# A change to a kernel

A Trainium2 kernel in Tile for eight cores. Each change is traced through the code before it is run; then its result is given, and at the end why.

## The inputs

From the reference program:

~~~python
kernel_name = 'mk_adaln_d1_jaxref_r4_22f9aa'
~~~

The reference program's inputs, by name, type and shape, before any split over the cores:

~~~text
L0_attn_x: bfloat16 [2, 1024, 512]
L0_attn_Wq: bfloat16 [512, 512]
L0_attn_Wk: bfloat16 [32, 512]
L0_attn_Wv: bfloat16 [32, 512]
L0_attn_Wo: bfloat16 [512, 512]
L0_attn_w_pre: bfloat16 [512]
L0_attn_w_qn: bfloat16 [32]
L0_attn_w_kn: bfloat16 [32]
L0_ffn_router_weight: bfloat16 [64, 512]
L0_ffn_e_bias: bfloat16 [64]
L0_ffn_w_gate: bfloat16 [64, 512, 176]
L0_ffn_w_up: bfloat16 [64, 512, 176]
L0_ffn_w_down: bfloat16 [64, 176, 512]
L0_ffn_sh_gate: bfloat16 [512, 176]
L0_ffn_sh_up: bfloat16 [512, 176]
L0_ffn_sh_down: bfloat16 [176, 512]
L0_c: bfloat16 [2, 512]
L0_wmod: bfloat16 [512, 3072]
~~~

## The kernel

This version passes the check below. Parts that the changes do not touch are left out, as marked.

~~~python
import numpy as np
import ml_dtypes
import concourse.bass as bass
from concourse import mybir
from concourse.libnrt import CoreAddress
from concourse.replica_groups import get_dma_mask_from_physical, logical_to_physical_core_id
BF = mybir.dt.bfloat16
F16 = mybir.dt.float16
F32 = mybir.dt.float32
I32 = mybir.dt.int32
AF = mybir.ActivationFunctionType
ALU = mybir.AluOpType
AX = mybir.AxisListType
GROUPS = [list(range(8))]
SYNC = mybir.DependencyInfo(mybir.DependencyClass.Sync, mybir.DependencyReason.DATA)
def input_shard_spec():
    return {
        "L0_attn_x": ("core_a", None, None),
        "L0_c": ("core_a", None),
        "L0_ffn_w_gate": (("core_a", "core_b", "hbm"), None, None),
        "L0_ffn_w_up": (("core_a", "core_b", "hbm"), None, None),
        "L0_ffn_w_down": (("core_a", "core_b", "hbm"), None, None),
    }
def _consts():
    p = np.arange(128)
    j, i2 = p // 16, p % 16
    eye = np.eye(128)
    blk = (p[:, None] // 32 == p[None, :] // 32) * 1.0
    l1 = (j[:, None] < j[None, :]) / 16.0
    bd = (j[:, None] == j[None, :]) / 16.0
    l2 = ((j[:, None] == j[None, :]) & (i2[:, None] < i2[None, :])) / 16.0
    ones = np.ones((128, 128))
    cb = np.concatenate([eye, blk, ones], 1).astype(ml_dtypes.bfloat16)
    cb2 = np.concatenate([l1, bd, l2, ones / 16.0, eye / 16.0, 256.0 * eye], 1).astype(ml_dtypes.bfloat16)
    sel = np.zeros((128, 8, 128))
    for bl in range(8):
        for a in range(16):
            sel[a * 8 + np.arange(8), bl, bl * 16 + a] = 1.0
    rid = np.zeros((128, 2, 4, 2))
    for r in range(4):
        for b in range(2):
            for m in range(2):
                rid[:, b, r, m] = (4 * b + r) * 256 + 2 * p + m + 1
    ridx = np.repeat(rid.reshape(128, 16, 1), 8, 2)
    dm = (p[:, None] % 8 == np.arange(8)[None, :]) * 1.0
    c16 = np.concatenate([sel.reshape(128, 1024), ridx.reshape(128, 128), dm], 1).astype(np.float16)
    c32 = eye.astype(np.float32)
    d = np.arange(32)
    inv = 1.0 / 10000.0 ** (np.arange(0, 32, 2, dtype=np.float32) / 32)
    o = np.arange(256)
    rope = np.zeros((4, 128, 2, 256), np.float32)
    mask = np.zeros((4, 4, 32, 160))
    c = np.arange(32)
    tq = np.zeros((4, 128, 2), np.float32)
    for r in range(4):
        tok = 128 * (o // 32) + 32 * r + o % 32
        ang = (tok[None, :].astype(np.float32) * inv[d % 16][:, None]).astype(np.float32)
        sgn = np.where(d < 16, -1.0, 1.0)[:, None]
        rope[r, :, 0] = np.tile(np.cos(ang), (4, 1))
        rope[r, :, 1] = np.tile(np.sin(ang) * sgn, (4, 1))
        mask[r, :, 0, :128] = p // 32 > r
        mask[r, :, 1:, 32 * r:32 * r + 32] = np.eye(32)[1:]
        mask[r, :, :, 128:] = -30000.0 * (c[:, None] > c[None, :])
        mask[r, :, 0, 128:] = -30000.0
        tq[r] = tok.reshape(2, 128).T
    key = np.ascontiguousarray(np.broadcast_to(np.arange(1024.0, dtype=np.float32), (128, 1024)))
    return cb, cb2, c16, c32, rope.reshape(4, 128, 512), mask.reshape(4, 128, 160).astype(ml_dtypes.bfloat16), tq, key
def kernel(tc, ins, outs):
    nc = tc.nc
    x_d, c_d = ins["L0_attn_x"], ins["L0_c"]
    out = outs[0]
    cb_n, cb2_n, c16_n, c32_n, rope_n, mask_n, tq_n, key_n = _consts()
    cb_d = nc.inline_tensor(cb_n, "cst_bf")
    cb2_d = nc.inline_tensor(cb2_n, "cst_bf2")
    c16_d = nc.inline_tensor(c16_n, "cst_f16")
    c32_d = nc.inline_tensor(c32_n, "cst_f32")
    rope_d = nc.inline_tensor(rope_n, "cst_rope")
    mask_d = nc.inline_tensor(mask_n, "cst_mask")
    tq_d = nc.inline_tensor(tq_n, "cst_tq")
    key_d = nc.inline_tensor(key_n, "cst_key")
    hall = nc.dram_tensor("hall", [2048, 512], BF)
    paccs = [nc.dram_tensor("pacc%d" % a, [2048, 512], BF) for a in range(1)]
    rowd = nc.dram_tensor("rowd", [12, 128], BF)
    rowg = nc.dram_tensor("rowg", [2, 4, 128], F32)
    V, S, T, G, SY = nc.vector, nc.scalar, nc.tensor, nc.gpsimd, nc.sync
    pid = nc.partition_id()
    rr = pid % 4
    bb = pid // 4
    def after(inst, dep):
        tc.add_manual_dep(inst.ins, dep.ins.name, SYNC, reason="start after")
        return inst
    S.preload_act_table_set("natural_log_exp_and_others")
    with tc.sbuf_pool(name="cst", bufs=1) as cp, tc.sbuf_pool(name="main", bufs=1) as mp:
        def ctile(shape, dt, name):
            return cp.tile(shape, dt, name=name)
        x_sb = ctile([128, 2, 512], BF, "x_sb")
        cbt = ctile([128, 3, 128], BF, "cbt")
        cbt2 = ctile([128, 6, 128], BF, "cbt2")
        rows = ctile([10, 128], BF, "rows")
        wq_sb = ctile([128, 4, 512], BF, "wq_sb")
        wkv_sb = ctile([32, 2, 512], BF, "wkv_sb")
        rope = ctile([128, 2, 256], F32, "rope")
        msk = ctile([128, 160], BF, "msk")
        ident32 = ctile([128, 128], F32, "ident32")
        c16 = ctile([128, 1160], F16, "c16")
        wo_sb = ctile([128, 4, 512], BF, "wo_sb")
        wr_sb = ctile([64, 512], BF, "wr_sb")
# ... lines 108 to 113 left out
        shd = ctile([88, 2, 512], BF, "shd")
        kb = ctile([128, 8, 4, 32], BF, "kb")
        vsb = ctile([128, 8, 32], BF, "vsb")
        qT = ctile([128, 4, 256], BF, "qT")
        oT = ctile([128, 4, 2, 128], BF, "oT")
        osq = ctile([128, 4, 2, 128], BF, "osq")
        woT = ctile([128, 4, 512], BF, "woT")
        wrP = ctile([128, 4, 2, 64], F32, "wrP")
        CL = ctile([128, 2, 64], F32, "CL")
# ... lines 123 to 134 left out
        sbb, cbb = cbsb[:, 0, :], cbsb[:, 1, :]
        ident, blk, ones = cbt[:, 0, :], cbt[:, 1, :], cbt[:, 2, :]
        selm = c16[:, 0:1024].rearrange("p (a b) -> p a b", a=8)
        ridx = c16[:, 1024:1152]
        dmask = c16[:, 1152:1160]
        ENG = {mybir.EngineType.PE, mybir.EngineType.Activation, mybir.EngineType.DVE, mybir.EngineType.Pool}
        with tc.psum_pool(name="psS", bufs=3) as sp, tc.psum_pool(name="psO", bufs=1) as op_, tc.manual_schedule(engines=ENG):
          with tc.sbuf_pool(name="w1", bufs=1) as wp, tc.sbuf_pool(name="w2", bufs=3) as wa:
            wmod = wp.tile([128, 4, 3072], BF, name="wmod")
            wmod_v = ins["L0_wmod"][:, :].rearrange("(k p) n -> p k n", p=128)
            xv = x_d[0, :, :].rearrange("(j r i m) f -> j r i (m f)", r=4, i=16, m=2)
            S.dma_start(out=rows[0:4, :], in_=c_d[0, :].rearrange("(k p) -> k p", p=128))
            SY.dma_start(out=x_sb[:].rearrange("p m f -> p (m f)"), in_=xv[:, bass.ds(rr, 1), :, :].rearrange("j a i f -> j (a i) f"))
            S.dma_start(out=cbt[:].rearrange("p a b -> p (a b)"), in_=cb_d[:, :])
            G.dma_start(out=rows[8:9, :].rearrange("o (a d) -> o a d", a=4), in_=ins["L0_attn_w_qn"][:].unsqueeze(0).unsqueeze(0).broadcast_to([1, 4, 32]))
# ... lines 150 to 155 left out
            S.dma_start(out=wq_sb[:], in_=ins["L0_attn_Wq"][:, :].rearrange("(o p) n -> p o n", p=128))
            SY.dma_start(out=rope[:].rearrange("p a b -> p (a b)"), in_=rope_d[bass.ds(rr, 1), :, :].rearrange("a p f -> (a p) f"))
            SY.dma_start(out=msk[:], in_=mask_d[bass.ds(rr, 1), :, :].rearrange("a p f -> (a p) f"))
            SY.dma_start(out=wmod[:, :, 1024:3072], in_=wmod_v[:, :, 1024:3072])
            def S_():
                return sp.tile([128, 2, 512], F32, name="S")
            def Sb_():
                return sp.tile([128, 2, 1024], BF, name="S")
            def O_(shape, dt=F32):
                return op_.tile(shape, dt, name="O")
            def M_(shape, dt=F32):
                return op_.tile(shape, dt, name="M")
            wz = wp.tile([128, 512], BF, name="wz")
            V.memset(wz[:].bitcast(I32), 0)
            warm_ps = [O_([128, 512])]
            def warm(n, cols=512):
                for _ in range(n):
                    T.matmul(warm_ps[0][:, 0:cols], wz[:, 0:128], wz[:, 0:cols], start=True, stop=True)
            eps_ln = ctile([128, 1], F32, "eps_ln")
            eps_rms = ctile([128, 1], F32, "eps_rms")
            ones32 = wp.tile([128, 128], F32, name="ones32")
            zt = wp.tile([128, 2048], BF, name="zt")
# ... lines 178 to 181 left out
            rT_ps = M_([128, 4], BF)
            T.transpose(rT_ps[:], rows[0:4, :], ident[0:4, 0:4])
            kps = Sb_()
            kpv = kps[:, 0, 0:256].rearrange("p (a k d) -> p a k d", a=2, k=4)
            for k in range(4):
                for a in range(2):
                    T.transpose(kpv[:, a, k, :], wkv_sb[:, a, 128 * k:128 * k + 128], ident[0:32, 0:32])
            warm(5)
            rT = wp.tile([128, 10], F32, name="rT")
            sil = wp.tile([128, 4], F32, name="sil")
            sc = wp.tile([128, 4, 2], BF, name="sc")
            wkv = wp.tile([128, 2, 4, 32], BF, name="wkv")
            V.tensor_copy(rT[:, 0:4], rT_ps[:])
            S.activation(sil[:], rT[:, 0:4], AF.Exp, scale=-1.0)
            V.tensor_scalar(sil[:], sil[:], 1.0, None, ALU.add)
            V.reciprocal(sil[:], sil[:])
            V.tensor_tensor(sil[:], sil[:], rT[:, 0:4], ALU.mult)
            V.tensor_copy(sc[:, :, 0], sil[:])
# ... lines 200 to 202 left out
            wkT = wp.tile([128, 4, 2, 128], BF, name="wkT")
# ... lines 204 to 209 left out
            st = wp.tile([128, 2, 6], F32, name="st")
            mv = wp.tile([128, 2, 2], F32, name="mv")
            rs = wp.tile([128, 2], F32, name="rs")
            xn = wp.tile([128, 2, 512], BF, name="xn")
            for m in range(2):
                V.bn_stats(st[:, m, :], x_sb[:, m, :])
            for m in range(2):
                V.bn_aggr(mv[:, m, :], st[:, m, :])
            S.activation(rs[:], mv[:, :, 1], AF.Ln, bias=eps_ln[:])
            S.activation(rs[:], rs[:], AF.Exp, scale=-0.5)
            for m in range(2):
                V.tensor_scalar(xn[:, m, :], x_sb[:, m, :], mv[:, m, 0:1], rs[:, m:m + 1], ALU.subtract, ALU.mult)
            def modT_mm(ps, cols, ks=range(4)):
                n = len(cols)
                for k in ks:
                    for c_ in range(n):
                        T.matmul(ps[:, c_, :], wmod[:, k, cols[c_]:cols[c_] + 128], sc[:, k, :], start=(k == 0 and c_ == 0), stop=(k == 3 and c_ == n - 1))
# ... lines 227 to 229 left out
            wqT = wp.tile([128, 4, 512], BF, name="wqT")
            wqR = wp.tile([128, 4, 512], BF, name="wqR")
            wqp = Sb_()
            def wq_tr(kh):
                for kk in range(2):
                    for oc in range(4):
                        T.transpose(wqp[:, kh, 512 * kk + 128 * oc:512 * kk + 128 * oc + 128], wq_sb[:, oc, 128 * (2 * kh + kk):128 * (2 * kh + kk) + 128], ident)
            def wq_ev(kh):
                S.copy(wqT[:, 2 * kh:2 * kh + 2, :].rearrange("p a b -> p (a b)"), wqp[:, kh, :])
            def wq_rot(kh):
                s4 = wqT[:, 2 * kh:2 * kh + 2, :].rearrange("p k (a h d) -> p (k a) h d", a=16, h=2)
                r4 = wqR[:, 2 * kh:2 * kh + 2, :].rearrange("p k (a h d) -> p (k a) h d", a=16, h=2)
                V.tensor_copy(r4[:, :, 0, :], s4[:, :, 1, :])
                V.tensor_copy(r4[:, :, 1, :], s4[:, :, 0, :])
            wq_tr(0)
            wq_ev(0)
            hps = Sb_()
            hv = hps[:].rearrange("p b (k m t) -> p (b k) m t", k=4, m=2)
            hvk = lambda k: hps[:, k // 2, 512 * (k % 2):512 * (k % 2) + 256].rearrange("p (m t) -> p m t", m=2)
            for k in range(4):
                for m in range(2):
                    T.transpose(hvk(k)[:, m, :], xn[:, m, 128 * k:128 * k + 128], ident)
            modT_mm(mA, colsA, (2, 3))
            V.tensor_reduce(modc[:, 0:8], mA[:], AX.X, ALU.add)
            V.tensor_scalar(modc[:, 4:8], modc[:, 4:8], 1.0, None, ALU.add)
            wq_tr(1)
            h1T = wp.tile([128, 4, 128, 2], BF, name="h1T")
# ... lines 257 to 271 left out
            sqk = wp.tile([128, 256], BF, name="sqk")
# ... lines 273 to 275 left out
            rstk = wp.tile([128, 256], F32, name="rstk")
            S.activation(rstk[:], ssk[:], AF.Ln, scale=1.0 / 32, bias=eps_rms[:])
            S.activation(rstk[:], rstk[:], AF.Exp, scale=-0.5)
            t1k = wp.tile([128, 256], F32, name="t1k")
            t2k = wp.tile([128, 256], F32, name="t2k")
# ... lines 281 to 285 left out
            wkq = wp.tile([128, 1], F32, name="wkq")
# ... lines 287 to 289 left out
            kT = wp.tile([128, 256], BF, name="kT")
            vT = wp.tile([32, 256], BF, name="vT")
# ... lines 292 to 296 left out
            kall = wp.tile([128, 8, 256], BF, name="kall")
            vall = wp.tile([32, 8, 256], BF, name="vall")
            qst = {}
            def q_mm(pr):
                qp = S_()
                for rot in range(2):
                    for gi in range(2):
                        for k in range(4):
                            T.matmul(qp[:, rot, 256 * gi:256 * gi + 256], (wqR if rot else wqT)[:, k, 128 * (2 * pr + gi):128 * (2 * pr + gi) + 128], h1[:, k, :], start=(k == 0), stop=(k == 3))
                qst[pr] = qp
            def q_act(pr):
                qp = qst[pr]
                sq = wp.tile([128, 512], BF, name="sqq")
# ... lines 310 to 312 left out
                rst = wp.tile([128, 512], F32, name="rstq")
                S.activation(rst[:], ss[:], AF.Ln, scale=1.0 / 32, bias=eps_rms[:])
                S.activation(rst[:], rst[:], AF.Exp, scale=-0.5)
                t1 = wp.tile([128, 2, 256], F32, name="t1q")
                t2 = wp.tile([128, 2, 256], F32, name="t2q")
# ... lines 318 to 320 left out
            def q_fin(pr, t1, t2, rst, E):
                E.tensor_tensor(t1[:], t1[:], t2[:], ALU.add)
                E.tensor_tensor(qT[:, 2 * pr:2 * pr + 2, :], t1[:], rst[:].rearrange("p (g o) -> p g o", g=2), ALU.mult)
# ... lines 324 to 331 left out
            vb = wp.tile([32, 8, 4, 32], BF, name="vb")
# ... lines 333 to 346 left out
            PIECES = (((0, 0), (1, 256), (7, 480)), ((2, 0), (3, 192), (4, 352)), ((5, 0), (6, 96)))
            WID = (512, 480, 160)
            steps = [(g, u, hp) for g in range(4) for u in range(3) for hp in range(2)]
            S_t, P_t, O_t = {}, {}, {}
            def emit_S(i):
                g, u, hp = steps[i]
                st_ = S_t[i] = S_()
                last = len(PIECES[u]) - 1
                for q, (jx, off) in enumerate(PIECES[u]):
                    n = 256 - 32 * jx
                    for hh in range(2):
                        hs = slice(64 * hp + 32 * hh, 64 * hp + 32 * hh + 32)
                        T.matmul(st_[:, hh, off:off + n], kb[hs, jx].rearrange("p r i -> p (r i)"), qT[hs, g, 32 * jx:256], start=(q == 0), stop=False)
                    for hh in range(2):
                        hs = slice(64 * hp + 32 * hh, 64 * hp + 32 * hh + 32)
                        T.matmul(st_[:, hh, off:off + 32], msk[hs, 0:128], msk[hs, 128:160], start=False, stop=(q == last))
            def emit_exp(i):
                g, u, hp = steps[i]
                pt = P_t[i] = wa.tile([128, 2, 512], BF, name="P", bufs=4)
                S.activation(pt[:, :, 0:WID[u]], S_t[i][:, :, 0:WID[u]], AF.Exp)
            def emit_PV(s_):
                g, u, _ = steps[2 * s_]
                if u == 0:
                    O_t[g] = O_([128, 2, 256])
                O = O_t[g]
                for w_i in range(2):
                    for (jx, off) in PIECES[u]:
                        n = 256 - 32 * jx
                        for h in range(4):
                            lt = vsb[:, jx, :] if w_i == 0 else ones[:, 0:32]
                            T.matmul(O[32 * h:32 * h + 32, w_i, 32 * jx:256], lt, P_t[2 * s_ + h // 2][:, h % 2, off:off + n], start=(jx == 0 and w_i == 0), stop=(jx == 6 and w_i == 1))
            oc_t = {}
            def norm_copy(g):
                oc_t[g] = wa.tile([128, 2, 256], F32, name="ocp")
                V.tensor_copy(oc_t[g][:], O_t[g][:])
            def norm_rec(g, q0, q1):
                V.reciprocal(oc_t[g][:, 1, 64 * q0:64 * q1], oc_t[g][:, 1, 64 * q0:64 * q1])
            def norm_fin(g):
                V.tensor_tensor(oT[:, g].rearrange("p m t -> p t m"), oc_t[g][:, 0, :].rearrange("p (t m) -> p t m", m=2), oc_t[g][:, 1, :].rearrange("p (t m) -> p t m", m=2), ALU.mult)
                G.tensor_tensor(osq[:, g], oT[:, g], oT[:, g], ALU.mult)
            colsB = [1536 + 128 * i for i in range(8)]
            colsG = [1024 + 128 * i for i in range(4)] + [2560 + 128 * i for i in range(4)]
            sg = wp.tile([128, 8], F32, name="sg")
            rsb_ = wp.tile([8, 128], BF, name="rsb_")
            rsg_ = wp.tile([8, 128], F32, name="rsg_")
            rsi_ = wp.tile([8, 128], F32, name="rsi_")
            wqk = wp.tile([128, 2], F32, name="wqk")
            wabb = wp.tile([128, 1], BF, name="wabb")
            fl = wp.tile([1, 2], F32, name="fl")
            fi = wp.tile([1, 1], I32, name="fi")
            hold = {}
            def f_modb():
                hold["b"] = M_([128, 8, 2])
                modT_mm(hold["b"], colsB)
            def g_modb():
                V.tensor_reduce(modc[:, 8:16], hold["b"][:], AX.X, ALU.add)
                V.tensor_scalar(modc[:, 12:16], modc[:, 12:16], 1.0, None, ALU.add)
            def f_modg():
                hold["g"] = M_([128, 8, 2])
                modT_mm(hold["g"], colsG)
            def g_modg():
                V.tensor_reduce(modg[:], hold["g"][:], AX.X, ALU.add)
                V.tensor_scalar(sg[:], modg[:], 0.0, 2.0, ALU.is_ge, ALU.mult)
                V.scalar_tensor_tensor(modg[:], modg[:], -1.0, modg[:], ALU.mult, ALU.max)
                V.tensor_scalar(modg[:], modg[:], 0.25, None, ALU.max)
                V.scalar_tensor_tensor(modg[:], sg[:], -1.0, modg[:], ALU.add, ALU.mult)
                for oc in range(4):
                    G.tensor_scalar(wo_sb[:, oc, :], wo_sb[:, oc, :], modg[:, oc:oc + 1], None, ALU.mult)
            def f_rows():
                hold["r"] = M_([8, 2, 128])
                T.transpose(hold["r"][0:8, 0, :], modc[:, 8:16], ident32[:])
                T.transpose(hold["r"][0:8, 1, :], modg[:], ident32[:])
            def g_rows():
                V.tensor_copy(rsb_[:], hold["r"][0:8, 0, :])
                V.tensor_copy(rsg_[:], hold["r"][0:8, 1, :])
                SY.dma_start(out=rowd[0:8, :], in_=rsb_[:])
                V.reciprocal(rsi_[:], rsg_[:])
                SY.dma_start(out=rowg[0], in_=rsg_[4:8, :])
                SY.dma_start(out=rowg[1], in_=rsi_[4:8, :])
                SY.dma_start(out=cbsb[:].rearrange("p a f -> p (a f)"), in_=rowd[0:8, :].rearrange("a f -> (a f)").partition_broadcast(128))
                SY.dma_start(out=gbb[:].rearrange("p a f -> p (a f)"), in_=rowg[:, :, :].rearrange("s a f -> (s a f)").partition_broadcast(128))
            def f_wo(k):
                hold[k] = M_([128, 512], BF)
                for oc in range(4):
                    T.transpose(hold[k][:, 128 * oc:128 * oc + 128], wo_sb[:, oc, 128 * k:128 * k + 128], ident)
            def g_wo(k):
                V.tensor_scalar(woT[:, k, :], hold[k][:], wpre[:, k:k + 1], None, ALU.mult)
            def f_wr():
                hold["wr"] = M_([128, 4, 64], BF)
                for k in range(4):
                    T.transpose(hold["wr"][:, k, :], wr_sb[:, 128 * k:128 * k + 128], ident[0:64, 0:64])
            def g_wr():
                V.tensor_tensor(wrP[:, :, 0, :], hold["wr"][:], modc[:, 12:16].unsqueeze(2).broadcast_to([128, 4, 64]), ALU.mult)
                V.tensor_tensor(wrP[:, :, 1, :], hold["wr"][:], modc[:, 8:12].unsqueeze(2).broadcast_to([128, 4, 64]), ALU.mult)
            def f_cl():
                hold["cl"] = M_([128, 128])
                for k in range(4):
                    T.matmul(hold["cl"][:], ones32[:], wrP[:, k].rearrange("p a e -> p (a e)"), start=(k == 0), stop=(k == 3))
            def g_cl():
                V.tensor_copy(CL[:].rearrange("p a e -> p (a e)"), hold["cl"][:])
            def f_guard():
                hold["wab"] = M_([1, 128])
                T.matmul(hold["wab"][:], wabb[:], ident, start=True, stop=True)
            def g_guard():
                V.tensor_reduce(fl[:, 0:1], hold["wab"][:], AX.X, ALU.max)
                V.tensor_scalar(fl[:, 0:1], fl[:, 0:1], 60.0, None, ALU.is_le)
                V.tensor_copy(fi[:], fl[:, 0:1])
            vps2 = {}
            def f_v():
                vps2[0] = M_([128, 8, 32], BF)
                for jx in range(8):
                    T.transpose(vps2[0][:, jx, :], vb[:, jx].rearrange("p r i -> p (r i)"), ident[0:32, 0:32])
            fill = [(f_guard, g_guard), (f_modb, g_modb), (f_modg, g_modg), (f_rows, g_rows), (f_wr, g_wr), (f_cl, g_cl)]
            fill += [(lambda k=k: f_wo(k), lambda k=k: g_wo(k)) for k in range(4)]
            emit_S(0)
            emit_S(1)
            f_v()
            V.tensor_copy(vsb[:], vps2[0][:])
            V.scalar_tensor_tensor(wqk[:, 0:1], wkq[:], -1.0, wkq[:], ALU.mult, ALU.max)
            V.tensor_scalar(wabb[:], wqk[:, 0:1], 32.3, 1e30, ALU.mult, ALU.min)
            G.memset(ones32[:], 1.0)
            G.memset(cneg[:], -15.0 / 32)
# ... lines 469 to 480 left out
                    if i + 2 < 24:
                        emit_S(i + 2)
                    if i == 1:
                        q1 = q_act(1)
                        q_fin(1, *q1, G)
                emit_PV(s_)
                if pend is not None:
                    pend()
                    pend = None
                if 1 <= s_ <= 10:
                    fill[s_ - 1][0]()
                    pend = fill[s_ - 1][1]
                if g > 0:
                    norm_rec(g - 1, 0, 2) if u == 0 else norm_rec(g - 1, 2, 4) if u == 1 else norm_fin(g - 1)
                if u == 2 and g < 3:
                    norm_copy(g)
                if s_ == 0:
                    for pacc in paccs:
                        for q in range(4):
                            after(SY.dma_start(out=pacc[512 * q:512 * q + 512, :].rearrange("(p a) f -> p (a f)", p=128), in_=zt[:]), kcopy)
                    for e in range(8):
                        after(SY.dma_start(out=wg[:, e], in_=ins["L0_ffn_w_gate"][e, :, :].rearrange("(p k) i -> p k i", p=128)), kcopy)
                        after(SY.dma_start(out=wu[:, e], in_=ins["L0_ffn_w_up"][e, :, :].rearrange("(p k) i -> p k i", p=128)), kcopy)
                        after(SY.dma_start(out=wd[:, e], in_=ins["L0_ffn_w_down"][e, :, :].rearrange("(c p) n -> p c n", p=88)), kcopy)
            safe = nc.values_load(fi[:], min_val=0, max_val=1)
            rec = wp.tile([128, 256], F32, name="rec")
            S.activation(rec[:], O_t[3][:, 1, :], AF.Ln)
            S.activation(rec[:], rec[:], AF.Exp, scale=-1.0)
            V.tensor_tensor(oT[:, 3].rearrange("p m t -> p t m"), O_t[3][:, 0, :].rearrange("p (t m) -> p t m", m=2), rec[:].rearrange("p (t m) -> p t m", m=2), ALU.mult)
            V.tensor_tensor(osq[:, 3], oT[:, 3], oT[:, 3], ALU.mult)
            yps = S_()
            ssp = M_([128, 2])
            def wo_mm():
                for g in range(4):
                    for m in range(2):
                        T.matmul(yps[:, m, :], oT[:, g, m, :], woT[:, g, :], start=(g == 0), stop=(g == 3))
                for m in range(2):
                    for g in range(4):
                        T.matmul(ssp[:, m:m + 1], osq[:, g, m, :], ones[:, 0:1], start=(g == 0), stop=(g == 3))
            wo_mm()
            with tc.If(safe < 1):
                with tc.sbuf_pool(name="wf", bufs=1) as wf:
                    tq = wf.tile([128, 2], F32, name="tq", bufs=1)
                    key = wf.tile([128, 1024], F32, name="key", bufs=1)
                    SY.dma_start(out=tq[:], in_=tq_d[bass.ds(rr, 1), :, :].rearrange("a p f -> (a p) f"))
                    SY.dma_start(out=key[:], in_=key_d[:, :])
                    for mt in range(2):
                        neg = wf.tile([128, 1024], F32, name="neg")
                        V.tensor_scalar(neg[:], key[:], tq[:, mt:mt + 1], -1e30, ALU.is_gt, ALU.mult)
                        for g in range(4):
                            of = O_([128, 128])
                            for h in range(4):
                                hs = slice(32 * h, 32 * h + 32)
                                sps = S_()
                                for half in range(2):
                                    T.matmul(sps[:, half, :], qT[hs, g, 128 * mt:128 * mt + 128], kb[hs, 4 * half:4 * half + 4].rearrange("p j r i -> p (j r i)"), start=True, stop=True)
                                sm_ = wf.tile([128, 1024], F32, name="sm_")
                                V.tensor_tensor(sm_[:], sps[:].rearrange("p a b -> p (a b)"), neg[:], ALU.add)
                                mxf = wf.tile([128, 1], F32, name="mxf")
                                V.tensor_reduce(mxf[:], sm_[:], AX.X, ALU.max)
                                V.tensor_scalar(mxf[:], mxf[:], -1.0, None, ALU.mult)
                                pe_ = sm_
                                su = wf.tile([128, 1], F32, name="su")
                                S.activation(pe_[:], sm_[:], AF.Exp, bias=mxf[:])
                                V.tensor_reduce(su[:], pe_[:], AX.X, ALU.add)
                                V.reciprocal(su[:], su[:])
                                pn = wf.tile([128, 1024], BF, name="pn")
                                V.tensor_scalar(pn[:], pe_[:], su[:], None, ALU.mult)
                                ptp = Sb_()
                                for jx in range(8):
                                    T.transpose(ptp[:, 0, 128 * jx:128 * jx + 128], pn[:, 128 * jx:128 * jx + 128], ident)
                                pts = wf.tile([128, 8, 128], BF, name="pts")
                                V.tensor_copy(pts[:].rearrange("p a b -> p (a b)"), ptp[:, 0, :])
                                for jx in range(8):
                                    T.matmul(of[hs, :], vsb[:, jx, :], pts[:, jx, :], start=(jx == 0), stop=(jx == 7))
                            V.tensor_copy(oT[:, g, :, 64 * mt:64 * mt + 64].rearrange("p m t -> p t m"), of[:].rearrange("p (t m) -> p t m", m=2))
                    for g in range(4):
                        V.tensor_tensor(osq[:, g], oT[:, g], oT[:, g], ALU.mult)
                    wo_mm()
          with tc.sbuf_pool(name="w3", bufs=1, reuse_waits="tile") as wp, tc.sbuf_pool(name="w4", bufs=3, reuse_waits="tile") as wa:
            r2 = wp.tile([128, 2], F32, name="r2")
            S.activation(r2[:], ssp[:], AF.Ln, scale=1.0 / 512, bias=eps_rms[:])
            S.activation(r2[:], r2[:], AF.Exp, scale=-0.5)
            st2 = wp.tile([128, 2, 6], F32, name="st2")
            mv2 = wp.tile([128, 2, 2], F32, name="mv2")
            rs2 = wp.tile([128, 2], F32, name="rs2")
            nm = wp.tile([128, 2], F32, name="nm")
            x2p = S_()
            x2T = wp.tile([128, 2, 4, 128], F32, name="x2T")
            lgp = O_([128, 2, 64])
            xnb = wp.tile([128, 2, 512], BF, name="xnb")
            for m in range(2):
                V.scalar_tensor_tensor(x2[:, m, :], yps[:, m, :], r2[:, m:m + 1], x_sb[:, m, :], ALU.mult, ALU.add)
                for k in range(4):
                    T.transpose(x2p[:, m, 128 * k:128 * k + 128], x2[:, m, 128 * k:128 * k + 128], ident32[:])
                S.copy(x2T[:, m].rearrange("p k t -> p (k t)"), x2p[:, m, :])
            for m in range(2):
                V.bn_stats(st2[:, m, :], x2[:, m, :])
            for m in range(2):
                V.bn_aggr(mv2[:, m, :], st2[:, m, :])
            S.activation(rs2[:], mv2[:, :, 1], AF.Ln, bias=eps_ln[:])
            S.activation(rs2[:], rs2[:], AF.Exp, scale=-0.5)
            for m in range(2):
                for k in range(4):
                    T.matmul(lgp[:, m, :], x2T[:, m, k, :], wrP[:, k, 0, :], start=(m == 0 and k == 0), stop=(m == 1 and k == 3))
            V.scalar_tensor_tensor(nm[:], mv2[:, :, 0], -1.0, rs2[:], ALU.mult, ALU.mult)
            lg = wp.tile([128, 2, 64], F32, name="lg")
            for m in range(2):
                S.activation(xnb[:, m, :], x2[:, m, :], AF.Identity, scale=rs2[:, m:m + 1], bias=nm[:, m:m + 1])
                V.scalar_tensor_tensor(lg[:, m, :], CL[:, 0, :], nm[:, m:m + 1], CL[:, 1, :], ALU.mult, ALU.add)
            for m in range(2):
                V.scalar_tensor_tensor(lg[:, m, :], lgp[:, m, :], rs2[:, m:m + 1], lg[:, m, :], ALU.mult, ALU.add)
            sc_ = wp.tile([128, 2, 64], F32, name="sc_")
            scf = wp.tile([128, 2, 64], F32, name="scf")
            S.activation(sc_[:], lg[:], AF.Exp, scale=-1.0)
            S.activation(sc_[:], sc_[:], AF.Ln, bias=1.0)
            S.activation(sc_[:], sc_[:], AF.Exp, scale=-1.0)
            V.tensor_tensor(h2r[:], xnb[:], cbb.unsqueeze(1).broadcast_to([128, 2, 512]), ALU.mult)
            V.tensor_tensor(h2r[:], h2r[:], sbb.unsqueeze(1).broadcast_to([128, 2, 512]), ALU.add)
            cch = tc.collective(replica_groups=GROUPS, shared_outs=[hall[:, :]], sems=1, stream="h")
            with cch as cc:
                inc = cc.remote_dma_broadcast_einops(hall[:, :].rearrange("(r p m) f -> p r (m f)", r=8, m=2), h2r[:].rearrange("p m f -> p (m f)"), remote_sem=cc.sems[0], repeat="R p f -> S p R f")
                G.tensor_scalar(scf[:], sc_[:], 1e-30, None, ALU.max)
                sb_ = wp.tile([128, 2, 64], F32, name="sb_")
                V.tensor_tensor(sb_[:], sc_[:], ebias[:].unsqueeze(1).broadcast_to([128, 2, 64]), ALU.add)
                s8 = sb_[:].rearrange("p m (g e) -> p (m g) e", e=8)
                h4 = wp.tile([128, 16, 4], F32, name="h4")
                l4 = wp.tile([128, 16, 4], F32, name="l4")
                cd = wp.tile([128, 16, 10], F32, name="cd")
                V.tensor_tensor(h4[:], s8[:, :, 0:4], s8[:, :, 4:8], ALU.max)
                V.tensor_tensor(l4[:], s8[:, :, 0:4], s8[:, :, 4:8], ALU.min)
                V.tensor_tensor(cd[:, :, 0:2], h4[:, :, 0:2], h4[:, :, 2:4], ALU.add)
                V.tensor_tensor(cd[:, :, 2:4], h4[:, :, 0:4:2], h4[:, :, 1:4:2], ALU.add)
                V.tensor_tensor(cd[:, :, 4:5], h4[:, :, 0:1], h4[:, :, 3:4], ALU.add)
                V.tensor_tensor(cd[:, :, 5:6], h4[:, :, 1:2], h4[:, :, 2:3], ALU.add)
                V.tensor_tensor(cd[:, :, 6:10], h4[:], l4[:], ALU.add)
                gs = wp.tile([128, 2, 8], F32, name="gs")
                V.tensor_reduce(gs[:].rearrange("p m g -> p (m g)"), cd[:], AX.X, ALU.max)
                gm = wp.tile([128, 2, 8], F32, name="gm")
                g4 = wp.tile([128, 2, 8], F32, name="g4")
                gr = wp.tile([128, 2, 8], F32, name="gr")
                mk = wp.tile([128, 2, 64], F32, name="mk")
                mx = wp.tile([128, 2, 8], F32, name="mx")
                rp = wp.tile([128, 2, 64], F32, name="rp")
                wts = wp.tile([128, 2, 64], F32, name="wts")
                sm = wp.tile([128, 2], F32, name="sm")
                wtb = wp.tile([128, 2, 64], BF, name="wtb")
                for m in range(2):
                    V.max(gm[:, m, :], gs[:, m, :])
                V.tensor_copy(g4[:], gm[:, :, 0:4].unsqueeze(2).broadcast_to([128, 2, 2, 4]).rearrange("p m a b -> p m (a b)")) if False else V.memset(g4[:], -3e38)
                V.tensor_copy(g4[:, :, 0:4], gm[:, :, 0:4])
                for m in range(2):
                    V.match_replace(gr[:, m, :], g4[:, m, :], gs[:, m, :], -1e30)
                V.scalar_tensor_tensor(mk[:].rearrange("p m (g e) -> p (m g) e", e=8), gr[:].rearrange("p m g -> p (m g)").unsqueeze(2).broadcast_to([128, 16, 8]), -1e30, s8, ALU.is_equal, ALU.mult)
                for m in range(2):
                    V.max(mx[:, m, :], mk[:, m, :])
                for m in range(2):
                    V.match_replace(rp[:, m, :], mx[:, m, :], mk[:, m, :], -1e30)
                V.scalar_tensor_tensor(wts[:], rp[:], -1e30, scf[:], ALU.is_equal, ALU.mult)
                V.tensor_reduce(sm[:], wts[:], AX.X, ALU.add)
                V.tensor_scalar(sm[:], sm[:], 1e-20, 0.4, ALU.add, ALU.mult)
                V.reciprocal(sm[:], sm[:])
                for m in range(2):
                    V.tensor_scalar(wtb[:, m, :], wts[:, m, :], sm[:, m:m + 1], None, ALU.mult)
                h2p = Sb_()
                h2Tb = wp.tile([128, 4, 2, 128], BF, name="h2Tb")
                for k in range(4):
                    for m in range(2):
                        T.transpose(h2p[:, 0, 256 * k + 128 * m:256 * k + 128 * m + 128], h2r[:, m, 128 * k:128 * k + 128], ident)
                S.copy(h2Tb[:].rearrange("p k m t -> p (k m t)"), h2p[:, 0, :])
                cc.wait_inc(cc.sems[0], inc, acquire=[hall[:, :]])
            def gu_mm(rhs, g_w, u_w):
                gu = S_()
                for i_, w in enumerate((g_w, u_w)):
                    for c in range(2):
                        for k in range(4):
                            T.matmul(gu[0:88, i_, 256 * c:256 * c + 256], w[:, k, 88 * c:88 * c + 88], rhs[:, k, :], start=(k == 0), stop=(k == 3))
                return gu
            def act_mul(gu):
                sl = wa.tile([88, 512], F32, name="sl")
                S.activation(sl[:], gu[0:88, 0, :], AF.Silu)
                aT = wa.tile([88, 2, 256], BF, name="aT")
                V.tensor_tensor(aT[:].rearrange("p c t -> p (c t)"), sl[:], gu[0:88, 1, :], ALU.mult)
                return aT
            def down(aT, d_w):
                y = S_()
                for h in range(2):
                    for c in range(2):
                        T.matmul(y[:, h, :], aT[:, c, 128 * h:128 * h + 128], d_w[:, c, :], start=(c == 0), stop=(c == 1))
                return y
            gu = gu_mm(h2Tb[:].rearrange("p k m t -> p k (m t)"), shg, shu)
            with tc.collective(replica_groups=GROUPS, shared_outs=[wt_all[:]], sems=1, stream="w") as cc:
                inc = cc.remote_dma_broadcast_einops(wt_all[:].rearrange("p r m e -> p r (m e)"), wtb[:].rearrange("p m e -> p (m e)"), remote_sem=cc.sems[0], repeat="R p f -> S p R f")
                shaT = act_mul(gu)
                cc.wait_inc(cc.sems[0], inc, acquire=[wt_all[:]])
            wsel = wt_all[:, :, :, bass.ds(pid * 8, 8)]
            se = wp.tile([128, 2, 4, 2, 8], BF, name="se")
            Sm = wp.tile([128, 2, 4, 8], BF, name="Sm")
            w16 = wp.tile([128, 8, 2, 8], F16, name="w16")
            V.tensor_scalar(se[:].rearrange("p b r m e -> p (b r) m e"), wsel, 0.0, None, ALU.is_gt)
            V.tensor_tensor(Sm[:], se[:, :, :, 0, :], se[:, :, :, 1, :], ALU.add)
            V.tensor_copy(w16[:], wsel)
            pp = M_([128, 2, 4, 2, 8])
            pf = pp[:].rearrange("p b r m e -> p (b r m e)")
            T.matmul(pf, ident, cneg[:], start=True, stop=False)
            T.matmul(pf, cbt2[:, 5, :], se[:].rearrange("p b r m e -> p (b r m e)"), start=False, stop=False)
            for m in range(2):
# ... lines 688 to 695 left out
                T.matmul(o_, cbt2[:, 2, :], Sm[:], start=False, stop=False)
            T.matmul(pp[:, :, :, 1, :], cbt2[:, 4, :], se[:, :, :, 0, :], start=False, stop=True)
            MAG = 1.5 * 2.0 ** 23
            bq = wp.tile([128, 128], F16, name="bq")
            aq = wp.tile([128, 128], F16, name="aq")
            V.tensor_scalar(bq[:], pf, MAG, MAG, ALU.add, ALU.subtract)
            V.tensor_tensor(aq[:], pf, bq[:], ALU.subtract)
            abv = wp.tile([128, 4, 2048], F16, name="big")
            a4 = lambda v: abv[:, v, :].rearrange("p (t a e) -> p t a e", t=16, a=16)
            A, B = a4(0), a4(1)
            BV = abv[:, 2:4, :].rearrange("p v (t a e) -> p v t a e", t=16, a=16)
# ... lines 707 to 711 left out
            V.tensor_tensor(A, bc(aq[:]), cc_(cA[:]), ALU.is_equal)
            tps = O_([128, 32, 8])
            for t in range(16):
                T.matmul(tps[:], A[:, t].rearrange("p a e -> p (a e)"), BV[:, :, t].rearrange("p v b e -> p v (b e)"), start=(t == 0), stop=(t == 15))
            M2 = wp.tile([128, 32, 8], F16, name="M2")
# ... lines 717 to 719 left out
            for bl in range(8):
                T.matmul(ups[:].rearrange("p v h e -> p (v h) e"), selm[:, bl, :], M2v[:, :, bl, :], start=(bl == 0), stop=(bl == 7))
            V.tensor_scalar(gix[:], ups[:, 0], -1.0, None, ALU.add)
            V.tensor_copy(wsl[:], ups[:, 1])
            def gather(e):
                for h in range(2):
                    G.indirect_dma_start(out=xg[:, 2 * e + h, :], out_offset=None, in_=hall[:, :], in_offset=bass.IndirectOffsetOnAxis(ap=gix[:, h, e:e + 1], axis=0), bounds_check=2047, oob_is_err=False)
            xT_t, gu_t, xp_t = {}, {}, {}
            def xpose(e):
                xps = (O_ if e % 2 else M_)([128, 4, 2, 128], BF)
                for h in range(2):
                    xv_ = xg[:, 2 * e + h, :].rearrange("p (q k) -> p k q", k=4)
                    for k in range(4):
                        T.transpose(xps[:, k, h, :], xv_[:, k, :], ident)
                xp_t[e] = xps
            def xcopy(e):
                xT_t[e] = wa.tile([128, 4, 256], BF, name="xT")
                V.tensor_copy(xT_t[e][:], xp_t[e][:].rearrange("p k h t -> p k (h t)"))
            prev = [[], []]
            def chain(e):
                return 0
            def finish(e, y):
                cur = []
                pacc = paccs[chain(e)]
                for h in range(2):
                    ys = wa.tile([128, 512], BF, name="ys%d" % h)
# ... lines 746 to 759 left out
            acc = wp.tile([128, 2, 512], F32, name="acc")
            oall = wp.tile([128, 2, 8, 512], BF, name="oall")
            G.memset(oall[:].bitcast(I32), 0)
            acch = wp.tile([128, 2, 2, 512], BF, name="acch")
            def shared_acc():
                V.tensor_tensor(acc[:], x2[:], gbb[:, 1, :].unsqueeze(1).broadcast_to([128, 2, 512]), ALU.mult)
                V.tensor_tensor(acc[:], shy[:], acc[:], ALU.add)
                V.tensor_copy(acch[:, 0], acc[:])
                V.tensor_tensor(acch[:, 1], acc[:], acch[:, 0], ALU.subtract)
# ... lines 769 to 774 left out
            rcv = wp.tile([128, 2, 8, 512], BF, name="big")
            fin = wp.tile([128, 2, 512], BF, name="fin")
# ... lines 777 to 779 left out
            def expert(e):
                aT = act_mul(gu_t[e])
                if e + 2 < 8:
                    xpose(e + 2)
                if e + 1 < 8:
                    gu_t[e + 1] = gu_mm(xT_t[e + 1], wg[:, e + 1], wu[:, e + 1])
                if e + 2 < 8:
                    xcopy(e + 2)
                y = down(aT, wd[:, e])
                if e + 5 < 8:
                    gather(e + 5)
                finish(e, y)
            def a2a(cc, a, m):
                incs[a, m] = cc.remote_dma_broadcast_einops(rcv[:, 2 * a + m], pv[a][m], remote_sem=cc.sems[m], rearrange="R (S p) f -> S p R f")
            def a2a_sum(cc, a, m):
                cc.wait_inc(cc.sems[m], incs[a, m], acquire=[rcv[:, 2 * a + m]])
                for R in range(8):
                    T.matmul(fps[m][:, 0, :], ident, rcv[:, 2 * a + m, R, :], start=False, stop=(R == 7))
# ... lines 798 to 827 left out
~~~

## The check

Each version is built for the chip and then run in the instruction-level simulator with its race detector on. The run must end, and the outputs must be finite and agree with the reference within bounds. A version can fail by a data race, a semaphore race, a deadlock, NaN or inf, wrong values, a read of memory that it has not written, or a refusal by the build. The simulator fills memory that was never written with NaN and refuses most reads of bytes that still belong to an earlier tile. Tile gives a tile its slot at its first write; tiles of one tag take their slots in the order in which the code first writes them, while other ready work may be reordered; a deadlock over slots is found when the kernel is built.

## Change 1, to the kernel above

~~~diff
--- before.py
+++ after.py
@@ -51,7 +51,7 @@
     rope = np.zeros((4, 128, 2, 256), np.float32)
     mask = np.zeros((4, 4, 32, 160))
     c = np.arange(32)
-    tq = np.zeros((4, 128, 2), np.float32)
+    tq = np.zeros((4, 128, 8), np.float32)
     for r in range(4):
         tok = 128 * (o // 32) + 32 * r + o % 32
         ang = (tok[None, :].astype(np.float32) * inv[d % 16][:, None]).astype(np.float32)
@@ -62,7 +62,7 @@
         mask[r, :, 1:, 32 * r:32 * r + 32] = np.eye(32)[1:]
         mask[r, :, :, 128:] = -30000.0 * (c[:, None] > c[None, :])
         mask[r, :, 0, 128:] = -30000.0
-        tq[r] = tok.reshape(2, 128).T
+        tq[r] = np.tile(tok.reshape(2, 128).T, (1, 4))
     key = np.ascontiguousarray(np.broadcast_to(np.arange(1024.0, dtype=np.float32), (128, 1024)))
     return cb, cb2, c16, c32, rope.reshape(4, 128, 512), mask.reshape(4, 128, 160).astype(ml_dtypes.bfloat16), tq, key
 def kernel(tc, ins, outs):
@@ -520,40 +520,43 @@
             wo_mm()
             with tc.If(safe < 1):
                 with tc.sbuf_pool(name="wf", bufs=1) as wf:
-                    tq = wf.tile([128, 2], F32, name="tq", bufs=1)
+                    tq = wf.tile([128, 8], F32, name="tq", bufs=1)
                     key = wf.tile([128, 1024], F32, name="key", bufs=1)
+                    ofb = wf.tile([128, 4, 2, 128], BF, name="ofb", bufs=1)
                     SY.dma_start(out=tq[:], in_=tq_d[bass.ds(rr, 1), :, :].rearrange("a p f -> (a p) f"))
                     SY.dma_start(out=key[:], in_=key_d[:, :])
-                    for mt in range(2):
+                    with tc.For_i(0, 8, 1) as it:
                         neg = wf.tile([128, 1024], F32, name="neg")
-                        V.tensor_scalar(neg[:], key[:], tq[:, mt:mt + 1], -1e30, ALU.is_gt, ALU.mult)
-                        for g in range(4):
-                            of = O_([128, 128])
-                            for h in range(4):
-                                hs = slice(32 * h, 32 * h + 32)
-                                sps = S_()
-                                for half in range(2):
-                                    T.matmul(sps[:, half, :], qT[hs, g, 128 * mt:128 * mt + 128], kb[hs, 4 * half:4 * half + 4].rearrange("p j r i -> p (j r i)"), start=True, stop=True)
-                                sm_ = wf.tile([128, 1024], F32, name="sm_")
-                                V.tensor_tensor(sm_[:], sps[:].rearrange("p a b -> p (a b)"), neg[:], ALU.add)
-                                mxf = wf.tile([128, 1], F32, name="mxf")
-                                V.tensor_reduce(mxf[:], sm_[:], AX.X, ALU.max)
-                                V.tensor_scalar(mxf[:], mxf[:], -1.0, None, ALU.mult)
-                                pe_ = sm_
-                                su = wf.tile([128, 1], F32, name="su")
-                                S.activation(pe_[:], sm_[:], AF.Exp, bias=mxf[:])
-                                V.tensor_reduce(su[:], pe_[:], AX.X, ALU.add)
-                                V.reciprocal(su[:], su[:])
-                                pn = wf.tile([128, 1024], BF, name="pn")
-                                V.tensor_scalar(pn[:], pe_[:], su[:], None, ALU.mult)
-                                ptp = Sb_()
-                                for jx in range(8):
-                                    T.transpose(ptp[:, 0, 128 * jx:128 * jx + 128], pn[:, 128 * jx:128 * jx + 128], ident)
-                                pts = wf.tile([128, 8, 128], BF, name="pts")
-                                V.tensor_copy(pts[:].rearrange("p a b -> p (a b)"), ptp[:, 0, :])
-                                for jx in range(8):
-                                    T.matmul(of[hs, :], vsb[:, jx, :], pts[:, jx, :], start=(jx == 0), stop=(jx == 7))
-                            V.tensor_copy(oT[:, g, :, 64 * mt:64 * mt + 64].rearrange("p m t -> p t m"), of[:].rearrange("p (t m) -> p t m", m=2))
+                        V.tensor_scalar(neg[:], key[:], tq[:, bass.ds(it, 1)], -1e30, ALU.is_gt, ALU.mult)
+                        qf = wf.tile([128, 128], BF, name="qf")
+                        V.tensor_copy(qf[:], qT[:].rearrange("p g t -> p (g t)")[:, bass.ds(it * 128, 128)])
+                        of = O_([128, 128])
+                        for h in range(4):
+                            hs = slice(32 * h, 32 * h + 32)
+                            sps = S_()
+                            for half in range(2):
+                                T.matmul(sps[:, half, :], qf[hs], kb[hs, 4 * half:4 * half + 4].rearrange("p j r i -> p (j r i)"), start=True, stop=True)
+                            sm_ = wf.tile([128, 1024], F32, name="sm_")
+                            V.tensor_tensor(sm_[:], sps[:].rearrange("p a b -> p (a b)"), neg[:], ALU.add)
+                            mxf = wf.tile([128, 1], F32, name="mxf")
+                            V.tensor_reduce(mxf[:], sm_[:], AX.X, ALU.max)
+                            V.tensor_scalar(mxf[:], mxf[:], -1.0, None, ALU.mult)
+                            su = wf.tile([128, 1], F32, name="su")
+                            S.activation(sm_[:], sm_[:], AF.Exp, bias=mxf[:])
+                            V.tensor_reduce(su[:], sm_[:], AX.X, ALU.add)
+                            V.reciprocal(su[:], su[:])
+                            pn = wa.tile([128, 2, 512], BF, name="P", bufs=4)[:].rearrange("p a b -> p (a b)")
+                            V.tensor_scalar(pn, sm_[:], su[:], None, ALU.mult)
+                            ptp = Sb_()
+                            for jx in range(8):
+                                T.transpose(ptp[:, 0, 128 * jx:128 * jx + 128], pn[:, 128 * jx:128 * jx + 128], ident)
+                            pts = wa.tile([128, 2, 512], BF, name="P", bufs=4)[:].rearrange("p a (b c) -> p (a b) c", c=128)
+                            V.tensor_copy(pts, ptp[:, 0, :].rearrange("p (a b) -> p a b", b=128))
+                            for jx in range(8):
+                                T.matmul(of[hs, :], vsb[:, jx, :], pts[:, jx, :], start=(jx == 0), stop=(jx == 7))
+                        V.tensor_copy(ofb[:].rearrange("p g a t -> p (g a t)")[:, bass.ds(it * 128, 128)], of[:])
+                    for g in range(4):
+                        V.tensor_copy(oT[:, g].rearrange("p m (a t) -> p a t m", a=2), ofb[:, g].rearrange("p a (t m) -> p a t m", m=2))
                     for g in range(4):
                         V.tensor_tensor(osq[:, g], oT[:, g], oT[:, g], ALU.mult)
                     wo_mm()
~~~

### Trace

1. Hunks in order.
 - Hunk 1: the `_consts` array `tq` grows from (4,128,2) to (4,128,8).
 - Hunk 2: it is filled with `np.tile(tok.reshape(2, 128).T, (1, 4))`.
 - Hunk 3 lies inside `with tc.If(safe < 1)`. SBUF tile `tq` becomes [128,8], and a new `ofb` [128,4,2,128] BF joins pool `wf`.
 - The static `mt` and `g` loops become `tc.For_i(0, 8, 1) as it`.
 - `tq`, `qT` and `ofb` are addressed with `bass.ds(it, ...)`, and a new `qf` [128,128] BF carries the query block.
 - `pn` and `pts` move from `wf` to tag `P` of pool `wa` (4 slots).
 - The copy into `oT` moves after the loop as four copies from `ofb`.
 - PSUM tags `S` (3 slots) and `O` (1 slot) are used as before. No collective or hand-written semaphore is edited.

2. Constant and its load. `tok` has 256 values, so `tok.reshape(2,128).T` is (128,2) and tiling by (1,4) gives (128,8). Column c holds half c % 2. The load `SY.dma_start(out=tq[:], in_=tq_d[bass.ds(rr, 1), :, :].rearrange("a p f -> (a p) f"))` takes [1,128,8] to [128,8], which matches the new tile. `inline_tensor(tq_n)` takes the shape from the array. No other printed line reads `tq_d` with a width of 2, and the whole reading body is in the diff. The shapes agree.

3. Does the flattened index map `it` to the right (g, mt)? `qT` is [128,4,256], so "p (g t)" has 1024 columns.
 - it=0: columns 0 to 127, g=0, first half; mask column 0 is half 0.
 - it=1: columns 128 to 255, g=0, second half; mask column 1 is half 1.
 - it=5: columns 640 to 767, g=2 (512 to 767), second half; mask column 5 is half 1.
 - it=7: columns 896 to 1023, g=3, second half; mask column 7 is half 1.
 The old code used `qT[hs, g, 128*mt:128*mt+128]`, which is the same block. The last access ends at 1024, so it stays in bounds.

4. Output side. `ofb` flattened "(g a t)" at it*128 is g=it//2, a=it%2, t=0..127, so eight trips write all 1024 columns. The old store was `oT[:, g, :, 64*mt:64*mt+64]` viewed "p m t -> p t m" from `of` viewed "(t m)". The new one views `oT[:, g]` as "p m (a t) -> p a t m" with a=2, so its address is m*128 + 64a + t, and reads `ofb[:, g]` as a, 2t+m. For g=2, a=1, t=3, m=1 the source is column 7 of the second half and the destination is 128+64+3=195 within g, as before. The extra stop in bf16 changes nothing, since `oT` was bf16 already and the second copy is exact. The patterns have three free dimensions, which fits the 4-D tensor layout.

5. Are the new operands legal?
 - `V.tensor_copy(qf[:], qT...[:, bass.ds(it * 128, 128)])` is a VectorE read at a register offset. The kernel already has that form in `wsel = wt_all[:, :, :, bass.ds(pid * 8, 8)]`, read by `V.tensor_scalar`.
 - The write to `ofb` is bf16 in SBUF at an offset of 256*it bytes, so it is aligned to the element and the narrow-PSUM-write rule does not touch it.
 - TensorE gets only `qf[hs]`, [32,128] at start partition 32h, paired with `kb[hs,...]` on the same partitions. Output [128,512] F32 fills one bank per half.
 - `tq[:, bass.ds(it, 1)]` is a [P,1] F32 pointer scalar whose address is in a register. The Trainium skill gives the pointer scalar as a [P,1] operand but does not say whether its address may be held in a register. This one stays open as a build risk.

6. Space. `wf` loses `pn` (2048 bytes) and `pts` (2048). It gains `ofb` (2048), `qf` (256) and 24 bytes of `tq`. The pool shrinks by about 1.7 KiB. Tag `P` keeps its shape [128,2,512] BF, so `wa` does not grow. No space fault can come from this hunk.

7. Tag `P` views. `pn` is [128,1024] after "p a b -> p (a b)", and `pn[:, 128*jx:...]` reads columns written in full by `V.tensor_scalar(pn, sm_[:], su[:], None, ALU.mult)`. `pts` viewed "p (a b) c" with c=128 is [128,8,128], since 512/128=4 and 2*4=8. The copy reads `ptp[:, 0, :]` as [128,8,128]. Each trip takes 4 × 2 = 8 tiles over 4 slots. Earlier holders `P_t` are read last by `emit_PV`, which precedes the If. Each `pn` is freed after its 8 transposes and each `pts` after its 8 matmuls, so a fifth request waits only on finished work.

8. Could PSUM slots lock inside the loop? `yps` holds one `S` slot across the If, because the first `wo_mm` wrote it and `x2` reads it later. Two `S` slots remain. In a trip the order is sps(h=0), ptp(h=0), sps(h=1), ptp(h=1) and so on. The `sps` for h=1 needs the `sps` slot of h=0, released by `V.tensor_tensor(sm_[:], sps...)`, which the `ptp` of h=0 itself depends on. There is no cycle. `ssp` holds `M`, and the loop does not ask for `M`. `of` asks for `O`, freed at loop entry by the reads of `O_t[3]` into `rec` and `oT`. At the next trip `of` follows the copy into `ofb`. The slots turn over.

9. Are accesses ordered across trips? `neg`, `qf` and `sm_` have one buffer each, and trip 1 rewrites `qf` after trip 0's matmuls read it. The default back edge is a full drain with all-engine barriers around the semaphore reset, and no `iteration_sync="staggered"` is given, so trips cannot overlap. Within a trip, Tile tracks these dependencies. On PSUM, `of[hs,:]` for h=0..3 lies in four different quadrants, each chain starting with `start=(jx == 0)`. The Trainium skill makes those zero regions independent.

10. Initialisation of `ofb`. It is created before the loop and first written inside it, at a register offset, then read whole after it. Eight trips cover all of it by step 4. Whether the builder binds a slot cleanly when that first write lies in the loop body is not settled by printed lines. Its one slot has no other claimant, so no earlier tile can still own it within the tag.

11. Loop inside the If, with long DMAs around. Loads of `wg`, `wu` and `wd` issued at `s_ == 0` may still be running at the If, and their waits come later. A back edge that resets semaphores must leave those counts valid, also when `safe` is 1 and the branch is skipped. Tile owns these semaphores, and no hand-written wait is among them. The guard takes the fallback only when `fl` exceeds 60; the value on these inputs is not printed, but `abs(wkq)*32.3` near unit norm weights would stay below it. The loop may therefore never run, leaving build legality as the main test.

12. Weighing. Indices, shapes, space, slots and value order all close. Open points are the register-addressed pointer scalar (step 5), the first write of `ofb` in the loop (step 10) and a loop nested in an If (step 11). All would show first as a refusal by the build, or less likely as a semaphore fault. The riskiest new access is the read of `ofb` after the loop. It is closed by `V.tensor_copy(ofb[:]...[:, bass.ds(it * 128, 128)], of[:])`, which over eight trips fills every column. The forecast is a pass.

Verdict before the run: it passes the check (chance of passing: 70 in 100).

### Result

The version deadlocked.

~~~text
concourse.bass_interp.DeadlockException: Deadlock detected!
Tile S_1316 (needed by I-1299, BassTileLoopBlock from kernel.py::528) is waiting for a slot of tag 'S' (without tag= or offset=, a tile's tag is its name) of pool 'psS' (bufs=3); only 1 of that tag's slots is held (by S_1272), but this control-flow block can't start until as many are free as its body uses.
If the tiles on a line above must be live at the same time, raise bufs= for their tag or give some of them another tag.
Core 0, ins I-1449, InstTensorCopy from kernel.py::559 deadlocked waiting for instruction I-1448, InstTensorCopy from kernel.py::557 to complete in instruction I-1449
Core 0, ins I-1449, InstTensorCopy from kernel.py::559 deadlocked waiting for instruction I-1299, BassTileLoopBlock from kernel.py::528 to start in instruction I-1449
Core 0, ins I-1450, InstTensorCopy from kernel.py::559 deadlocked waiting for instruction I-1448, InstTensorCopy from kernel.py::557 to complete in instruction I-1450
Core 0, ins I-1450, InstTensorCopy from kernel.py::559 deadlocked waiting for instruction I-1449, InstTensorCopy from kernel.py::559 to start in instruction I-1450
Core 0, ins I-1451, InstTensorCopy from kernel.py::559 deadlocked waiting for instruction I-1450, InstTensorCopy from kernel.py::559 to start in instruction I-1451
Core 0, ins I-1453, InstTensorTensor from kernel.py::561 deadlocked waiting for instruction I-1449, InstTensorCopy from kernel.py::559 to complete in instruction I-1453
Core 0, ins I-1453, InstTensorTensor from kernel.py::5
~~~

## Trying a fix

The message is cut at its end, but its Tile line is whole. `S_1316` is needed by the loop block I-1299 (line 528, `tc.For_i`), and one of the three `S` slots is held by `S_1272`. That must be `yps`: the first `wo_mm` wrote it, and it is read after the If. Each trip calls `S_()` and `Sb_()` for four heads, eight tiles, so its body likely takes all three slots; the block starts only when that many are free, and two are. Step 8 showed turnover inside the body, not this entry condition. I-1448 (line 557), I-1449 (559) and those after it only wait behind the block. The new `For_i` line set it off. A repair can limit the body to two `S` slots; reusing one `sps` and one `ptp` leaves `yps` and the pool untouched.

~~~diff
--- before.py
+++ after.py
@@ -532,7 +532,8 @@
                         V.tensor_copy(qf[:], qT[:].rearrange("p g t -> p (g t)")[:, bass.ds(it * 128, 128)])
                         of = O_([128, 128])
+                        sps = S_()
+                        ptp = Sb_()
                         for h in range(4):
                             hs = slice(32 * h, 32 * h + 32)
-                            sps = S_()
                             for half in range(2):
                                 T.matmul(sps[:, half, :], qf[hs], kb[hs, 4 * half:4 * half + 4].rearrange("p j r i -> p (j r i)"), start=True, stop=True)
@@ -548,5 +549,4 @@
                             pn = wa.tile([128, 2, 512], BF, name="P", bufs=4)[:].rearrange("p a b -> p (a b)")
                             V.tensor_scalar(pn, sm_[:], su[:], None, ALU.mult)
-                            ptp = Sb_()
                             for jx in range(8):
                                 T.transpose(ptp[:, 0, 128 * jx:128 * jx + 128], pn[:, 128 * jx:128 * jx + 128], ident)
~~~

The body now creates exactly two `S` tiles, so two free slots suffice beside `yps`. Each head rewrites `sps` after the add that reads it and `ptp` after the copy into `pts`; Tile tracks both, and engine order gives no cycle. No space is added. Tags `P` and `O` have no holder that must outlive the loop. The remaining risks are the register-addressed scalar in `tq` and the first write of `ofb` inside the loop, which the deadlock may have hidden. Chance of passing: 82 in 100.

The patched version passed the check.

The run confirms that two `S` tiles in the body let the block start beside `yps`; it does not show that the fallback arm ran, and nothing ran on a chip. The patch removes the fault that the build reported: the body now asks for no more `S` slots than are free. "I-1448 (line 557)" does not wait "behind the block": line 557 lies inside the loop. The body's count of three slots was marked likely.

## Why change 1 failed

The deciding rule comes from the message: a control-flow block "can't start until as many are free as its body uses". Two free slots were too few for the body. The old static loops had no `BassTileLoopBlock`; they took `sps` and `ptp` from the same three slots with `yps` live, and that kernel passed. How the enclosing `If` is counted is not printed.

On a chip. The build stops while the instructions are being ordered, so no program exists and nothing reaches a chip.

The trace in hindsight. The forecast was wrong at step 8. It counted correctly that "Two `S` slots remain", but closed with "There is no cycle" and "The slots turn over", reasoning as for an unrolled stream in which each request waits for an earlier release. The loop is admitted as a block instead. The eight requests, `bufs=3` and the live `yps` were all in the printed code, but the full rule is stated only by the message.

Step 12 then listed slots among the points that close, which was false, and kept only other risks open. The risks of steps 5, 10 and 11 did not come true as refusals: the patched version keeps `tq[:, bass.ds(it, 1)]`, the first write of `ofb` in the loop, and the loop inside the `If`. Step 11's claim that the guard value "would stay below" 60 is unsupported, since the lines that compute `wkq` are left out; the build stopped regardless of the branch. Steps 3, 4, 6 and 7 recount correctly.

To carry over. When a static loop becomes `For_i`, compare, for each pool tag, the slots its body uses with the slots left by tiles that stay live across the loop. A rotation that works unrolled does not show that the loop block can start.
